# A change to a kernel

A Trainium2 kernel in Tile for eight cores. Each change is traced through the code before it is run; then its result is given, and at the end why.

## The inputs

From the reference program:

~~~python
kernel_name = 'mk_cond_resid_d4_seqx_r2_b9a6c9'
~~~

The reference program's inputs, by name, type and shape, before any split over the cores:

~~~text
x: bfloat16 [128, 128, 2048]
cond_128: bfloat16 [128, 128]
fside_S_0: bfloat16 [128]
L0_cond_weight: bfloat16 [128, 32, 9]
L0_cond_c_weight: bfloat16 [128, 128]
L1_cond_W0: bfloat16 [128, 128]
L1_cond_b0: bfloat16 [128]
L1_cond_W1: bfloat16 [128, 128]
L1_cond_b1: bfloat16 [128]
L1_cond_W2: bfloat16 [128, 8]
L1_cond_b2: bfloat16 [8]
L1_cond_weight: bfloat16 [8, 128, 128, 1]
L1_cond_bias_k: bfloat16 [8, 128]
L2_cond_W0: bfloat16 [128, 128]
L2_cond_b0: bfloat16 [128]
L2_cond_W1: bfloat16 [128, 128]
L2_cond_b1: bfloat16 [128]
L2_cond_W2: bfloat16 [128, 8]
L2_cond_b2: bfloat16 [8]
L2_cond_weight: bfloat16 [8, 128, 128, 1]
L2_cond_bias_k: bfloat16 [8, 128]
L3_cond_weight: bfloat16 [128, 32, 9]
L3_cond_c_weight: bfloat16 [128, 128]
~~~

## The kernel

This version passes the check below.

~~~python
from contextlib import ExitStack
from concourse import bass, mybir
from concourse.libnrt import ArmIdentity, get_dma_mask_from_physical
from concourse.masks import make_identity
NB = 18
NSLOT = 4
NRING = 9
NARMS = 128
L = 2048
H = L // 4
BF = mybir.dt.bfloat16
F32 = mybir.dt.float32
ACTF = mybir.ActivationFunctionType
ALU = mybir.AluOpType
AX = mybir.AxisListType
ET = mybir.EngineType
def input_shard_spec():
    return {}
def _routes():
    arms = [ArmIdentity(k, n=NARMS) for k in range(NARMS)]
    return {a.logical: a for a in arms}
def kernel(tc, ins, outs):
    nc = tc.nc
    out = outs[0]
    x = ins["x"]
    with ExitStack() as es:
        pool = es.enter_context(tc.tile_pool(name="keep", bufs=1))
        pbig = es.enter_context(tc.tile_pool(name="pbig", bufs=6, space=bass.MemoryType.PSUM))
        psml = es.enter_context(tc.tile_pool(name="psml", bufs=2, space=bass.MemoryType.PSUM))
        def ps_small(shape, dt, name):
            return psml.tile(shape, dt, name=name, tag="psml")
        def pbig_tile(name, shape=(128, H), dt=F32):
            return pbig.tile(list(shape), dt, name=name, tag="pbig")
        def sb(name, shape, dt=BF, tag=None):
            return pool.tile(shape, dt, name=name, tag=tag or name)
        def pair(name, shape, dt=BF):
            return [sb(f"{name}{i}", shape, dt) for i in range(2)]
        rbuf = sb("rbuf", [128, NSLOT, 7, L])
        o_ring = [sb(f"o{i}", [128, L]) for i in range(NRING)]
        xn = pair("xn", [128, L])
        X_t = pair("X", [128, 4, 514])
        P_t = pair("P", [128, 4, 514])
        y_t = pair("y", [128, 4, H])
        acc_t = pair("acc", [128, 128], F32)
        acc_odd = sb("acc_odd", [128, 128], F32)
        m0_t = pair("m0", [128, 128])
        m1_t = pair("m1", [128, 128])
        MT_t = pair("MT", [128, 128])
        bm_t = pair("bm", [128, 4], F32)
        ident = sb("ident", [128, 128])
        cond = sb("cond", [128, 128])
        W0 = pair("W0", [128, 128])
        W1 = pair("W1", [128, 128])
        W2 = sb("W2", [128, 2, 8])
        brow = sb("brow", [1, 5, 128])
        b2row = sb("b2row", [1, 2, 8])
        bk = sb("bk", [16, 2, 128])
        wn = pair("wn", [128, 32, 9])
        wp = pair("wp", [128, 16, 32])
        cw = pair("cw", [128, 128])
        wk = pair("wk", [128, 8, 128])
        w2T = sb("w2T", [128, 8, 128])
        Wt = pair("Wt", [128, 12, 128])
        onesb = sb("onesb", [16, 128])
        warm = sb("warm", [1, 8], F32)
        S = sb("S", [128, 4, 32])
        G = sb("G", [128, 4], F32)
        condT = sb("condT", [128, NB])
        bias = sb("bias", [128, 2, NB], F32)
        ex = sb("ex", [128, 2, 2, 8], F32)
        att = sb("att", [128, 2, NB, 8], F32)
        rs = sb("rs", [128, 2, 2], F32)
        bkT = sb("bkT", [128, 2, 8], F32)
        NR = NB - 2
        bv = sb("bv", [128, 2, 2], F32)
        b1v = sb("b1v", [128, NB])
        b2rep = sb("b2rep", [128, 4, NB], F32)
        dg = o_ring[NRING - 1][:].rearrange("p (i k c) -> p i k c", i=2, k=8)
        zeros = o_ring[0]
        ident_sq = ident[:, 0:128]
        def x_at(r):
            return o_ring[r + 3] if r in (2, 3) else xn[r % 2]
        def load_x(r, p, lo=0, hi=L):
            b = p * 2 + r if r < 2 else p * 16 + (r - 2)
            nc.sync.dma_start(
                out=x_at(r)[:, lo:hi], in_=x[bass.ds(b, 1), :, lo:hi].rearrange("o c l -> (o c) l")
            )
        def slot(r):
            return r if r < NRING else 2 + (r - NRING) % (NRING - 2)
        def load_wk(i):
            nc.sync.dma_start(
                out=wk[i][:],
                in_=ins[f"L{i + 1}_cond_weight"][:, :, :, :].rearrange("k o i u -> o k (i u)"),
            )
        phys = _routes()
        mid, edge, head = H // 2, H // 2 + 16, H // 2 + 32
        es.enter_context(tc.manual_schedule())
        nc.vector.memset(zeros[:, 0:128], 0.0)
        nc.vector.memset(bk[:], 0.0)
        nc.scalar.dma_start(out=cond[:], in_=ins["cond_128"][:, :])
        nc.scalar.activation(warm[:], zeros[0:1, 0:8], ACTF.Gelu)
        nc.sync.dma_start(out=wn[0][:], in_=ins["L0_cond_weight"][:, :, :])
        for i in (0, 1):
            nc.scalar.dma_start(out=W0[i][:], in_=ins[f"L{i + 1}_cond_W0"][:, :])
        for i in (0, 1):
            nc.gpsimd.dma_start(out=brow[:, i, :], in_=ins[f"L{i + 1}_cond_b0"][:].unsqueeze(0))
        make_identity(nc, ident_sq)
        for i in (0, 1):
            nc.gpsimd.dma_start(out=brow[:, 2 + i, :], in_=ins[f"L{i + 1}_cond_b1"][:].unsqueeze(0))
        for i in (0, 1):
            nc.gpsimd.dma_start(out=b2row[:, i, :], in_=ins[f"L{i + 1}_cond_b2"][:].unsqueeze(0))
        nc.gpsimd.dma_start(out=brow[:, 4, :], in_=ins["fside_S_0"][:].unsqueeze(0))
        for i in (0, 1):
            nc.gpsimd.dma_start(out=bk[8 * i : 8 * i + 8, i, :], in_=ins[f"L{i + 1}_cond_bias_k"][:, :])
        pid = nc.partition_id()
        load_x(0, pid, 0, 4 * head)
        for i in (0, 1):
            nc.sync.dma_start(out=W1[i][:], in_=ins[f"L{i + 1}_cond_W1"][:, :])
        for i in (0, 1):
            nc.sync.dma_start(out=W2[:, i, :], in_=ins[f"L{i + 1}_cond_W2"][:, :])
        for i, ln in ((0, "L0"), (1, "L3")):
            nc.sync.dma_start(out=cw[i][:], in_=ins[f"{ln}_cond_c_weight"][:, :])
        load_x(0, pid, 4 * head, L)
        load_wk(0)
        nc.sync.dma_start(out=wn[1][:], in_=ins["L3_cond_weight"][:, :, :])
        load_wk(1)
        load_x(1, pid)
        load_x(2, pid)
        load_x(3, pid)
        nc.vector.memset(onesb[:], 1.0)
        for w in wp:
            nc.vector.memset(w[:, 0:3, :], 0.0)
            nc.vector.memset(w[:, 12:16, :], 0.0)
        for P in X_t + P_t:
            nc.vector.memset(P[:, :, 0:1], 0.0)
            nc.vector.memset(P[:, :, 513:514], 0.0)
        nc.vector.memset(G[:], 0.0)
        for g in range(4):
            nc.vector.memset(G[32 * g : 32 * g + 32, g : g + 1], 1.0)
        def warm_pe(n):
            pz = pbig_tile("pz", (128, 128))
            for _ in range(n):
                nc.tensor.matmul(pz[:], lhsT=zeros[:, 0:128], rhs=zeros[:, 0:128], start=True, stop=True)
        def evac(eng, o, i, b=None):
            if eng == "A":
                if b is None:
                    nc.scalar.copy(o, i)
                else:
                    nc.scalar.activation(o, i, ACTF.Identity, bias=b)
            elif b is None:
                nc.vector.tensor_copy(o, i)
            else:
                nc.vector.tensor_scalar(o, i, b, None, op0=ALU.add)
        def wp_fill(i, eng):
            eng.tensor_copy(wp[i][:, 3:12, :], wn[i][:].rearrange("p c t -> p t c"))
            eng.tensor_tensor(wp[i][:, 7, :], wp[i][:, 7, :], S[:, 0, :], op=ALU.add)
        def conv_weights(i, engs, groups=(0, 4, 8)):
            for a in groups:
                pw = pbig_tile("pw", (128, 4, 128), BF)
                for b in range(4):
                    nc.tensor.transpose(
                        pw[:, b, :],
                        wp[i][:, a + b : a + b + 4, :].rearrange("p t c -> p (t c)"),
                        ident_sq,
                    )
                evac(engs[a // 4], Wt[i][:, a : a + 4, :], pw[:])
        cwT = sb("cwT", [128, 2, 128], tag="wn0")
        def conv_bias_in():
            pc = ps_small([128, 2, 128], BF, "pc")
            for i in (0, 1):
                nc.tensor.transpose(pc[:, i, :], cw[i][:], ident_sq)
            nc.vector.tensor_copy(cwT[:], pc[:])
        def conv_bias():
            pb = ps_small([128, 2, NB], F32, "pb")
            for i in (0, 1):
                nc.tensor.matmul(pb[:, i, :], lhsT=cwT[:, i, :], rhs=condT[:], start=True, stop=False)
                nc.tensor.matmul(
                    pb[:, i, :], lhsT=brow[:, 4, :], rhs=onesb[0:1, 0:NB], start=False, stop=True
                )
            return pb
        def mlp(W, rhs, rows, h):
            ph = ps_small([128, 2, NB], F32, "ph")
            for i in (0, 1):
                nc.tensor.matmul(ph[:, i, :], lhsT=W[i][:], rhs=rhs(i), start=True, stop=False)
                nc.tensor.matmul(
                    ph[:, i, :], lhsT=brow[:, rows + i, :], rhs=onesb[0:1, 0:NB], start=False, stop=True
                )
            nc.scalar.activation(h[:], ph[:], ACTF.Gelu)
        def softmax_first(lg):
            v = lg[:, 0:32].rearrange("p (i r k) -> p i r k", i=2, r=2)
            mx = sb("mx", [128, 2, 2], F32)
            d = sb("d", [128, 2, 2, 8], F32)
            bb = sb("bb", [128, 2, 8], F32)
            nc.vector.tensor_copy(bb[:], lg[:, 32:48].rearrange("p (i k) -> p i k", i=2))
            nc.vector.tensor_tensor(
                d[:], v, bb[:].unsqueeze(2).broadcast_to([128, 2, 2, 8]), op=ALU.add
            )
            nc.vector.tensor_reduce(mx[:], d[:], axis=AX.X, op=ALU.max)
            nc.vector.tensor_tensor(
                d[:], d[:], mx[:].unsqueeze(3).broadcast_to([128, 2, 2, 8]), op=ALU.subtract
            )
            nc.scalar.activation(ex[:, :, 0:2, :], d[:], ACTF.Exp)
        def normalise_first(between):
            sm = sb("sm", [128, 2, 2], F32, tag="mx")
            nc.vector.tensor_reduce(sm[:], ex[:, :, 0:2, :], axis=AX.X, op=ALU.add)
            between[0]()
            nc.vector.reciprocal(rs[:], sm[:])
            between[1]()
            nc.vector.tensor_tensor(
                att[:, :, 0:2, :],
                ex[:, :, 0:2, :],
                rs[:].unsqueeze(3).broadcast_to([128, 2, 2, 8]),
                op=ALU.mult,
            )
        def mix_bias_first(one, two):
            pr = sb("pr", [128, 2, 2, 8], F32, tag="d")
            nc.vector.tensor_tensor(
                pr[:],
                att[:, :, 0:2, :],
                bkT[:].unsqueeze(2).broadcast_to([128, 2, 2, 8]),
                op=ALU.mult,
            )
            one()
            nc.vector.tensor_reduce(bv[:, :, 0:2], pr[:], axis=AX.X, op=ALU.add)
            two()
            return mix_bias_rows(bv[:], 0, 2)
        def mix_bias_rows(src, r0, n):
            nc.vector.tensor_copy(b1v[:, r0 : r0 + n], src[:, 0, :])
            gb = sb(f"gb{r0}", [128, 4, n])
            nc.vector.tensor_tensor(
                gb[:],
                G[:].unsqueeze(2).broadcast_to([128, 4, n]),
                src[:, 1, :].unsqueeze(1).broadcast_to([128, 4, n]),
                op=ALU.mult,
            )
            return gb
        def mix_bias_mm(gb, r0, n):
            p4 = ps_small([128, 4, n], F32, "p4")
            nc.tensor.matmul(p4[:], lhsT=S[:].rearrange("p a b -> p (a b)"), rhs=gb[:], start=True, stop=True)
            nc.vector.tensor_copy(b2rep[:, :, r0 : r0 + n], p4[:])
        def logits_rest(lg):
            for i in (0, 1):
                o = lg[0:NR, 8 * i : 8 * i + 8]
                nc.tensor.matmul(o, lhsT=h2[:, i, 2:NB], rhs=W2[:, i, :], start=True, stop=False)
                nc.tensor.matmul(o, lhsT=onesb[0:1, 0:NR], rhs=b2row[:, i, :], start=False, stop=True)
        aT = sb("aT", [NR, 2, 8])
        def softmax_rest(lg):
            v = lg[0:NR, 0:16].rearrange("p (i k) -> p i k", i=2)
            mx = sb("mxr", [NR, 2], F32)
            d = sb("dr", [NR, 2, 8], F32)
            nc.vector.tensor_reduce(mx[:], v, axis=AX.X, op=ALU.max)
            nc.vector.tensor_tensor(d[:], v, mx[:].unsqueeze(2).broadcast_to([NR, 2, 8]), op=ALU.subtract)
            nc.scalar.activation(d[:], d[:], ACTF.Exp)
            return d
        def normalise_rest(d, between=()):
            def step(n):
                if n < len(between):
                    between[n]()
            sm = sb("smr", [NR, 2], F32, tag="mxr")
            nc.vector.tensor_reduce(sm[:], d[:], axis=AX.X, op=ALU.add)
            step(0)
            rc = sb("rcr", [NR, 2], F32)
            nc.vector.reciprocal(rc[:], sm[:])
            step(1)
            nc.vector.tensor_tensor(aT[:], d[:], rc[:].unsqueeze(2).broadcast_to([NR, 2, 8]), op=ALU.mult)
            step(2)
            big = sb("big", [NR, 2, NR, 8])
            nc.vector.tensor_tensor(
                big[:],
                aT[:].unsqueeze(2).broadcast_to([NR, 2, NR, 8]),
                ident[0:NR, 0:NR].unsqueeze(1).unsqueeze(3).broadcast_to([NR, 2, NR, 8]),
                op=ALU.mult,
            )
            return big
        def spread_rest(big):
            prep = ps_small([128, 2, NR, 8], F32, "prep")
            nc.tensor.matmul(prep[:], lhsT=onesb[0:NR, :], rhs=big[:], start=True, stop=True)
            nc.vector.tensor_copy(att[:, :, 2:NB, :], prep[:])
        atT = sb("atT", [16, NR])
        def spread_bias():
            pat = ps_small([16, NR], BF, "pat")
            nc.tensor.transpose(pat[:], aT[:].rearrange("p i k -> p (i k)"), ident[0:NR, 0:NR])
            nc.vector.tensor_copy(atT[:], pat[:])
        def mix_bias_rest(atT):
            pbv = ps_small([128, 2, NR], F32, "pbv")
            for i in (0, 1):
                nc.tensor.matmul(pbv[:, i, :], lhsT=bk[:, i, :], rhs=atT[:], start=True, stop=True)
            return mix_bias_rows(pbv[:], 2, NR)
        def mats_bias_mm(r, o):
            for g in range(4):
                for j in range(4):
                    nc.tensor.matmul(
                        o[32 * j : 32 * j + 32, g : g + 1],
                        lhsT=m1_t[r % 2][:, 32 * g : 32 * g + 32],
                        rhs=b1v[:, r : r + 1],
                        start=True,
                        stop=True,
                    )
        def mats_mm(r, between=None):
            m0, m1, MT, bm = m0_t[r % 2], m1_t[r % 2], MT_t[r % 2], bm_t[r % 2]
            pm = ps_small([128, 132], F32, "pm")
            nc.tensor.matmul(pm[:, 0:128], lhsT=m0[:, 0:128], rhs=m1[:], start=True, stop=True)
            if between is None:
                mats_bias_mm(r, pm[:, 128:132])
                nc.scalar.copy(MT[:], pm[:, 0:128])
                nc.vector.tensor_tensor(bm[:], pm[:, 128:132], b2rep[:, :, r], op=ALU.add)
            else:
                nc.scalar.copy(MT[:], pm[:, 0:128])
                between()
                pmb = pbig_tile("pmb", (128, 4))
                mats_bias_mm(r, pmb[:])
                nc.vector.tensor_tensor(bm[:], pmb[:], b2rep[:, :, r], op=ALU.add)
        def stt_ops(r):
            ops = []
            for k in range(8):
                for i, w in ((0, wk[0]), (1, w2T)):
                    m = (m0_t, m1_t)[i][r % 2][:, 0:128]
                    acc = acc_t[i]
                    def op(i=i, k=k, w=w, m=m, acc=acc):
                        nc.vector.scalar_tensor_tensor(
                            m if k == 7 else acc[:],
                            w[:, k, :],
                            att[:, i, r, k : k + 1],
                            ident_sq if k == 0 else acc[:],
                            op0=ALU.mult,
                            op1=ALU.add,
                        )
                    ops.append(op)
            return ops
        queue = []
        def pop(n):
            for _ in range(min(n, len(queue))):
                queue.pop(0)()
        def poly_g(r, g, eng, lo=0, hi=H):
            ps = pbig_tile("psx")
            xv = x_at(r)[:].rearrange("p (m j) -> p j m", j=4)
            for j in range(4):
                nc.tensor.matmul(
                    ps[32 * j : 32 * j + 32, 0 : hi - lo],
                    lhsT=ident[:, 32 * g : 32 * g + 32],
                    rhs=xv[:, j, lo:hi],
                    start=True,
                    stop=True,
                )
            evac(eng, X_t[r % 2][:, g, 1 + lo : 1 + hi], ps[:, 0 : hi - lo])
        def conv_jp(i, r, jp, eng, lo=0, hi=H, between=None):
            src = (X_t, P_t)[i][r % 2]
            if i == 0:
                dst = y_t[r % 2][:, jp, lo:hi]
            else:
                dst = o_ring[slot(r)][:].rearrange("p (m j) -> p m j", j=4)[:, lo:hi, jp]
            ps = pbig_tile("psc")
            for s in range(3):
                for g in range(4):
                    nc.tensor.matmul(
                        ps[32 * g : 32 * g + 32, 0 : hi - lo],
                        lhsT=Wt[i][:, 4 * s - jp + 3, 32 * g : 32 * g + 32],
                        rhs=src[:, g, s + lo : s + hi],
                        start=s == 0,
                        stop=s == 2,
                    )
            if between is not None:
                between()
            evac(eng, dst, ps[:, 0 : hi - lo], bias[:, i, r : r + 1])
        def mix_g(r, g, eng, lo=0, hi=H):
            y, MT, bm = y_t[r % 2], MT_t[r % 2], bm_t[r % 2]
            ps = pbig_tile("psm")
            for j in range(4):
                nc.tensor.matmul(
                    ps[32 * j : 32 * j + 32, 0 : hi - lo],
                    lhsT=MT[:, 32 * g : 32 * g + 32],
                    rhs=y[:, j, lo:hi],
                    start=True,
                    stop=True,
                )
            evac(eng, P_t[r % 2][:, g, 1 + lo : 1 + hi], ps[:, 0 : hi - lo], bm[:, g : g + 1])
        def body(r, hi):
            def conv_in(jps):
                if r + 1 < hi:
                    for jp in jps:
                        conv_jp(0, r + 1, jp, "ADAA"[jp])
            for g in range(4):
                mix_g(r, g, "ADAA"[g])
                if g == 1:
                    pop(5)
            conv_in((0, 1))
            pop(3)
            for jp in range(4):
                conv_jp(1, r, jp, "ADAA"[jp])
                if jp == 1:
                    pop(5)
            conv_in((2,))
            pop(16)
            conv_in((3,))
            if r + 1 < hi:
                mats_mm(r + 1)
            if r + 2 < hi:
                for g in range(4):
                    poly_g(r + 2, g, "ADAA"[g])
                if r + 4 < hi:
                    load_x(r + 4, pid)
                queue.extend(stt_ops(r + 2))
        def body_half(r):
            for g in range(4):
                mix_g(r, g, "ADAD"[g])
            pop(3)
            conv_jp(0, r + 1, 0, "A")
            for lo in (0, mid):
                for jp in range(4):
                    conv_jp(1, r, jp, "AADA"[jp], lo, lo + mid)
                    if jp == 1:
                        pop(4)
            pop(16)
            for jp in range(1, 4):
                conv_jp(0, r + 1, jp, "ADAA"[jp])
            mats_mm(r + 1)
            for g in range(4):
                poly_g(r + 2, g, "ADAA"[g])
            load_x(r + 4, pid)
            queue.extend(stt_ops(r + 2))
        warm_pe(13)
        for g in range(4):
            q = slice(32 * g, 32 * g + 32)
            nc.vector.tensor_copy(S[q, :, :], ident[q, q].unsqueeze(1).broadcast_to([32, 4, 32]))
        wp_fill(0, nc.vector)
        pt = ps_small([128, 128], BF, "pt")
        nc.tensor.transpose(pt[:], cond[:], ident_sq)
        nc.vector.tensor_copy(condT[:, 0:2], pt[:, bass.ds(pid * 2, 2)])
        nc.vector.tensor_copy(condT[:, 2:NB], pt[:, bass.ds(pid * 16, 16)])
        warm_pe(5)
        h1 = sb("h1", [128, 2, NB])
        h2 = sb("h2", [128, 2, NB])
        lo0, lo1, lo2, lo3 = (0, head), (0, edge), (0, edge), (0, mid)
        hi0, hi1, hi2, hi3 = (head, H), (edge, H), (edge, H), (mid, H)
        def P(r, w, engs, gs=range(4)):
            for g in gs:
                poly_g(r, g, engs[g], *w)
        def C(r, w, engs, jps=range(4)):
            for jp in jps:
                conv_jp(0, r, jp, engs[jp], *w)
        def M(r, w, engs):
            for g in range(4):
                mix_g(r, g, engs[g], *w)
        def V(r, w, engs, at=None):
            for jp in range(4):
                conv_jp(1, r, jp, engs[jp], *w)
                if at and jp in at:
                    at[jp]()
        conv_weights(0, "D", (0,))
        mlp(W0, lambda i: condT[:], 0, h1)
        conv_weights(0, "-D", (4,))
        P(0, lo0, "AD", (0, 1))
        mlp(W1, lambda i: h1[:, i, :], 2, h2)
        nc.scalar.activation(warm[:], onesb[0:1, 0:8], ACTF.Exp)
        conv_weights(0, "--D", (8,))
        lg = ps_small([128, 48], F32, "lg")
        first = lg[:, 0:32].rearrange("p (i r k) -> p i r k", i=2, r=2)
        for i in (0, 1):
            for r in (0, 1):
                nc.tensor.matmul(
                    first[:, i, r, :],
                    lhsT=h2[:, i, r : r + 1].broadcast_to([128, 128]),
                    rhs=W2[:, i, :],
                    start=True,
                    stop=True,
                )
        nc.tensor.matmul(
            lg[:, 32:48], lhsT=onesb[0:1, :], rhs=b2row[:].rearrange("p i k -> p (i k)"), start=True, stop=True
        )
        softmax_first(lg)
        conv_bias_in()
        P(0, lo0, "--DA", (2, 3))
        P(0, hi0, "AAAA")
        pb = conv_bias()
        halves = [(i, k) for i in (0, 1) for k in range(8)]
        def diag(sel, eng, r=0, dst=dg):
            for i, k in sel:
                e = ex[:, i, r, k : k + 1]
                o = dst[:, i, k, :] if r == 0 else dst[:, k, :]
                if eng == "A":
                    nc.scalar.activation(o, ident_sq, ACTF.Copy, scale=e)
                else:
                    v = nc.vector if eng == "D" else nc.gpsimd
                    v.tensor_scalar(o, ident_sq, e, None, op0=ALU.mult)
        diag(halves[14:16], "P")
        wp_fill(1, nc.gpsimd)
        diag(halves[13:14], "P")
        tmp = o_ring[NRING - 2][:, 0:1024].rearrange("p (k c) -> p k c", k=8)
        nc.gpsimd.tensor_tensor(
            tmp, wk[0][:], ex[:, 0, 1, :].unsqueeze(2).broadcast_to([128, 8, 128]), op=ALU.mult
        )
        nc.gpsimd.tensor_tensor(tmp[:, 0:4], tmp[:, 0:4], tmp[:, 4:8], op=ALU.add)
        nc.gpsimd.tensor_tensor(tmp[:, 0:2], tmp[:, 0:2], tmp[:, 2:4], op=ALU.add)
        nc.gpsimd.tensor_tensor(acc_t[0][:], tmp[:, 0], tmp[:, 1], op=ALU.add)
        diag(halves[0:3], "D")
        nc.vector.tensor_copy(bias[:], pb[:])
        diag(halves[3:9], "D")
        C(0, lo1, "AAAA")
        paa = ps_small([128, 128], F32, "paa")
        for k in range(8):
            nc.tensor.matmul(paa[:], lhsT=dg[:, 0, k, :], rhs=wk[0][:, k, :], start=k == 0, stop=k == 7)
        pk = ps_small([128, 16], F32, "pk")
        for i in (0, 1):
            nc.tensor.matmul(pk[:], lhsT=bk[:, i, :], rhs=ident[0:16, 0:16], start=i == 0, stop=i == 1)
        normalise_first([lambda k=k: diag(halves[k : k + 1], "D") for k in (9, 10)])
        diag(halves[11:13], "D")
        def fold(pa, i, r, m):
            nc.vector.scalar_tensor_tensor(
                m[:, 0:128], pa[:], rs[:, i, r : r + 1], ident_sq, op0=ALU.mult, op1=ALU.add
            )
        fold(paa, 0, 0, m0_t[0])
        nc.vector.tensor_copy(bkT[:], pk[:].rearrange("p (i k) -> p i k", i=2))
        pab = pbig_tile("pab", (128, 128))
        for k in range(8):
            nc.tensor.matmul(pab[:], lhsT=wk[1][:, k, :], rhs=dg[:, 1, k, :], start=k == 0, stop=k == 7)
        gb0 = mix_bias_first(lambda: fold(pab, 1, 0, m1_t[0]), lambda: None)
        conv_weights(1, "AD", (0, 4))
        def fill():
            conv_weights(1, "--A", (8,))
            mix_bias_mm(gb0, 0, 2)
        mats_mm(0, fill)
        q, qe = mid // 2, mid // 2 + 16
        M(0, (0, qe), "ADAD")
        M(0, (qe, edge), "ADAD")
        lg2 = ps_small([128, 16], F32, "lg2")
        logits_rest(lg2)
        V(0, (0, q), "ADAD")
        dr = softmax_rest(lg2)
        V(0, (q, mid), "ADAD")
        C(0, hi1, "ADAD")
        big = normalise_rest(dr)
        for a in (0, 4):
            pw = pbig_tile("pw2", (128, 4, 128), BF)
            for b in range(4):
                nc.tensor.transpose(pw[:, b, :], wk[1][:, a + b, :], ident_sq)
            evac("DA"[a // 4], w2T[:, a : a + 4, :], pw[:])
        M(0, hi2, "ADAD")
        P(1, lo0, "AAAA")
        nc.vector.scalar_tensor_tensor(
            m0_t[1][:, 0:128], acc_t[0][:], rs[:, 0, 1:2], ident_sq, op0=ALU.mult, op1=ALU.add
        )
        def second_op(k):
            acc = (acc_t[1], acc_odd)[k % 2]
            a1 = att[:, 1, 1, k : k + 1]
            if k == 1:
                nc.vector.tensor_scalar(acc[:], w2T[:, k, :], a1, None, op0=ALU.mult)
            else:
                nc.vector.scalar_tensor_tensor(
                    acc[:], w2T[:, k, :], a1, ident_sq if k == 0 else acc[:], op0=ALU.mult, op1=ALU.add
                )
        for k in range(3):
            second_op(k)
        second_op(3)
        V(0, (mid, mid + q), "AADA", {2: lambda: [second_op(k) for k in range(4, 6)]})
        V(0, (mid + q, H), "AADA", {2: lambda: [second_op(k) for k in range(6, 8)]})
        spread_rest(big)
        spread_bias()
        nc.vector.tensor_tensor(m1_t[1][:, 0:128], acc_t[1][:], acc_odd[:], op=ALU.add)
        queue.extend(stt_ops(2))
        def half_round(r, fill):
            C(r, lo1, "AAAA")
            pop(16 if r > 1 else 2)
            mats_mm(r)
            if r > 1:
                queue.extend(stt_ops(r + 1))
            fill[0]()
            M(r, lo2, "ADAD")
            pop(2)
            C(r, hi1, "AA", (0, 1))
            pop(1)
            if r == 1:
                V(r, (0, q), "AADA", {1: lambda: pop(1)})
                V(r, (q, mid), "AADA", {3: lambda: pop(2)})
            else:
                V(r, lo3, "AADA", {1: lambda: pop(1), 3: lambda: pop(2)})
            C(r, hi1, "--AA", (2, 3))
            fill[1]()
            M(r, hi2, "ADAD")
            pop(2)
            fill[2]()
            V(r, hi3, "AADA", {1: lambda: pop(2), 3: lambda: pop(2)})
        ctx = {}
        half_round(
            1,
            [
                lambda: P(1, hi0, "AADA"),
                lambda: (ctx.update(gb=mix_bias_rest(atT)), P(2, (0, H), "A", (0,))),
                lambda: (mix_bias_mm(ctx["gb"], 2, NR), P(2, (0, H), "-ADA", (1, 2, 3))),
            ],
        )
        nsem = 7 * NSLOT + NSLOT + 1 + 7 * 8
        with tc.collective(replica_groups=[list(range(8))], shared_outs=[rbuf[:]], sems=nsem) as cc:
            recv = [cc.sems[7 * k : 7 * k + 7] for k in range(NSLOT)]
            credit = cc.sems[7 * NSLOT : 8 * NSLOT]
            done = cc.sems[8 * NSLOT]
            early = cc.sems[8 * NSLOT + 1 :]
            npart = [4, 4, 2, 2, 2, 2]
            pre = [early[7 * k : 7 * k + 7] for k in range(8)]
            def parts(r):
                n = npart[r] if r < 6 else 1
                k = sum(m - 1 for m in npart[: r % NSLOT])
                sems = pre[k : k + n - 1] + [recv[r % NSLOT]]
                return [(slice(i * L // n, (i + 1) * L // n), sems[i]) for i in range(n)]
            def exchange(lo, hi, first, last):
                for arm in tc.SwitchCoreId(engines=[ET.Pool, ET.SP], n=NARMS):
                    rank = arm.logical % 8
                    base = arm.logical - rank
                    root = phys[base]
                    if rank != 0:
                        mask = get_dma_mask_from_physical(int(arm), int(root))
                        for r in range(lo, hi):
                            s = r % NSLOT
                            if r >= NSLOT:
                                cc.wait_inc(credit[s], 1, block_collective=True)
                            for c, sems in parts(r):
                                cc.remote_dma(
                                    rbuf[:, s, rank - 1, c],
                                    o_ring[slot(r)][:, c],
                                    remote_sem=sems[rank - 1],
                                    pid=root.pa.pnc,
                                    routing_id=root.pa.rid,
                                    dma_engine_mask=mask,
                                )
                        continue
                    peers = [phys[base + p] for p in range(1, 8)]
                    incs = [bin(get_dma_mask_from_physical(int(q), int(arm))).count("1") for q in peers]
                    sent = 0
                    for r in range(first, last):
                        s = r % NSLOT
                        for c, sems in parts(r):
                            if r < 2:
                                nc.sync.dma_start(out=out[r, :, c], in_=o_ring[r][:, c])
                            for p in range(1, 8):
                                b = 2 * p + r if r < 2 else 16 * p + r - 2
                                cc.wait_inc(sems[p - 1], incs[p - 1], acquire=[rbuf[:, s, p - 1, c]])
                                nc.sync.dma_start(out=out[b, :, c], in_=rbuf[:, s, p - 1, c])
                        if r + NSLOT < NB:
                            for p, q in enumerate(peers):
                                m = get_dma_mask_from_physical(int(arm), int(q))
                                cc.remote_sem_update(
                                    credit[s],
                                    pid=q.pa.pnc,
                                    routing_id=q.pa.rid,
                                    dma_engine_mask=m & -m,
                                    release=[rbuf[:, s, p, :]],
                                    local_sem=done,
                                )
                                sent += 1
                    if sent:
                        cc.wait_inc(done, sent, block_collective=True)
            cut = NRING
            with tc.If(pid > 0):
                load_x(4, pid)
                load_x(5, pid)
                half_round(
                    2,
                    [
                        lambda: None,
                        lambda: P(3, (0, H), "A", (0,)),
                        lambda: P(3, (0, H), "-ADA", (1, 2, 3)),
                    ],
                )
                C(3, (0, H), "AA", (0, 1))
                pop(16)
                mats_mm(3)
                C(3, (0, H), "--DA", (2, 3))
                P(4, (0, H), "ADAA")
                load_x(6, pid)
                queue.extend(stt_ops(4))
                for r in range(3, 6):
                    body_half(r)
                for r in range(6, cut):
                    body(r, NB)
            exchange(0, cut, 0, 0)
            last = cut + NRING - 2
            with tc.If(pid > 0):
                for r in range(cut, last):
                    body(r, NB)
            exchange(cut, last, 0, 0)
            with tc.If(pid > 0):
                for r in range(last, NB):
                    body(r, NB)
            exchange(last, NB, 0, NB)
~~~

## The check

Each version is built for the chip and then run in the instruction-level simulator with its race detector on. The run must end, and the outputs must be finite and agree with the reference within bounds. A version can fail by a data race, a semaphore race, a deadlock, NaN or inf, wrong values, a read of memory that it has not written, or a refusal by the build. The simulator fills memory that was never written with NaN and refuses most reads of bytes that still belong to an earlier tile. Tile gives a tile its slot at its first write; tiles of one tag take their slots in the order in which the code first writes them, while other ready work may be reordered; a deadlock over slots is found when the kernel is built.

## Change 1, to the kernel above

~~~diff
--- before.py
+++ after.py
@@ -126,7 +126,6 @@
         load_wk(1)
         load_x(1, pid)
         load_x(2, pid)
-        load_x(3, pid)
         nc.vector.memset(onesb[:], 1.0)
         for w in wp:
             nc.vector.memset(w[:, 0:3, :], 0.0)
@@ -482,6 +481,10 @@
                 else:
                     v = nc.vector if eng == "D" else nc.gpsimd
                     v.tensor_scalar(o, ident_sq, e, None, op0=ALU.mult)
+        nsem = 7 * NSLOT + NSLOT + 1 + 35
+        cc = es.enter_context(
+            tc.collective(replica_groups=[list(range(8))], shared_outs=[rbuf[:]], sems=nsem)
+        )
         diag(halves[14:16], "P")
         wp_fill(1, nc.gpsimd)
         diag(halves[13:14], "P")
@@ -521,14 +524,14 @@
         mats_mm(0, fill)
         q, qe = mid // 2, mid // 2 + 16
         M(0, (0, qe), "ADAD")
-        M(0, (qe, edge), "ADAD")
         lg2 = ps_small([128, 16], F32, "lg2")
         logits_rest(lg2)
+        C(0, hi1, "A", (0,))
         V(0, (0, q), "ADAD")
-        dr = softmax_rest(lg2)
+        M(0, (qe, edge), "ADAD")
+        C(0, hi1, "-AD", (1, 2))
         V(0, (q, mid), "ADAD")
-        C(0, hi1, "ADAD")
-        big = normalise_rest(dr)
+        C(0, hi1, "---A", (3,))
         for a in (0, 4):
             pw = pbig_tile("pw2", (128, 4, 128), BF)
             for b in range(4):
@@ -551,133 +554,142 @@
         for k in range(3):
             second_op(k)
         second_op(3)
-        V(0, (mid, mid + q), "AADA", {2: lambda: [second_op(k) for k in range(4, 6)]})
-        V(0, (mid + q, H), "AADA", {2: lambda: [second_op(k) for k in range(6, 8)]})
-        spread_rest(big)
-        spread_bias()
+        V(0, hi3, "AADA", {2: lambda: [second_op(k) for k in range(4, 8)]})
         nc.vector.tensor_tensor(m1_t[1][:, 0:128], acc_t[1][:], acc_odd[:], op=ALU.add)
+        big = normalise_rest(softmax_rest(lg2))
         queue.extend(stt_ops(2))
         def half_round(r, fill):
             C(r, lo1, "AAAA")
-            pop(16 if r > 1 else 2)
+            pop(16 if r > 1 else 0)
             mats_mm(r)
             if r > 1:
                 queue.extend(stt_ops(r + 1))
             fill[0]()
             M(r, lo2, "ADAD")
             pop(2)
+            fill[1]()
             C(r, hi1, "AA", (0, 1))
             pop(1)
-            if r == 1:
-                V(r, (0, q), "AADA", {1: lambda: pop(1)})
-                V(r, (q, mid), "AADA", {3: lambda: pop(2)})
-            else:
-                V(r, lo3, "AADA", {1: lambda: pop(1), 3: lambda: pop(2)})
+            V(r, lo3, "AADA", {1: lambda: pop(1), 3: lambda: pop(2)})
             C(r, hi1, "--AA", (2, 3))
-            fill[1]()
+            fill[2]()
             M(r, hi2, "ADAD")
             pop(2)
-            fill[2]()
+            fill[3]()
             V(r, hi3, "AADA", {1: lambda: pop(2), 3: lambda: pop(2)})
         ctx = {}
         half_round(
             1,
             [
-                lambda: P(1, hi0, "AADA"),
+                lambda: (P(1, hi0, "AA", (0, 1)), spread_rest(big), spread_bias()),
+                lambda: P(1, hi0, "--DA", (2, 3)),
                 lambda: (ctx.update(gb=mix_bias_rest(atT)), P(2, (0, H), "A", (0,))),
                 lambda: (mix_bias_mm(ctx["gb"], 2, NR), P(2, (0, H), "-ADA", (1, 2, 3))),
             ],
         )
-        nsem = 7 * NSLOT + NSLOT + 1 + 7 * 8
-        with tc.collective(replica_groups=[list(range(8))], shared_outs=[rbuf[:]], sems=nsem) as cc:
-            recv = [cc.sems[7 * k : 7 * k + 7] for k in range(NSLOT)]
-            credit = cc.sems[7 * NSLOT : 8 * NSLOT]
-            done = cc.sems[8 * NSLOT]
-            early = cc.sems[8 * NSLOT + 1 :]
-            npart = [4, 4, 2, 2, 2, 2]
-            pre = [early[7 * k : 7 * k + 7] for k in range(8)]
-            def parts(r):
-                n = npart[r] if r < 6 else 1
-                k = sum(m - 1 for m in npart[: r % NSLOT])
-                sems = pre[k : k + n - 1] + [recv[r % NSLOT]]
-                return [(slice(i * L // n, (i + 1) * L // n), sems[i]) for i in range(n)]
-            def exchange(lo, hi, first, last):
-                for arm in tc.SwitchCoreId(engines=[ET.Pool, ET.SP], n=NARMS):
-                    rank = arm.logical % 8
-                    base = arm.logical - rank
-                    root = phys[base]
-                    if rank != 0:
-                        mask = get_dma_mask_from_physical(int(arm), int(root))
-                        for r in range(lo, hi):
-                            s = r % NSLOT
-                            if r >= NSLOT:
-                                cc.wait_inc(credit[s], 1, block_collective=True)
-                            for c, sems in parts(r):
-                                cc.remote_dma(
-                                    rbuf[:, s, rank - 1, c],
-                                    o_ring[slot(r)][:, c],
-                                    remote_sem=sems[rank - 1],
-                                    pid=root.pa.pnc,
-                                    routing_id=root.pa.rid,
-                                    dma_engine_mask=mask,
-                                )
-                        continue
-                    peers = [phys[base + p] for p in range(1, 8)]
-                    incs = [bin(get_dma_mask_from_physical(int(q), int(arm))).count("1") for q in peers]
-                    sent = 0
-                    for r in range(first, last):
+        recv = [cc.sems[7 * k : 7 * k + 7] for k in range(NSLOT)]
+        credit = cc.sems[7 * NSLOT : 8 * NSLOT]
+        done = cc.sems[8 * NSLOT]
+        early = cc.sems[8 * NSLOT + 1 :]
+        pre = [early[7 * k : 7 * k + 7] for k in range(5)]
+        cols = [slice(0, L // 2), slice(L // 2, L)]
+        qcols = [slice(0, L // 4), slice(L // 4, L // 2)]
+        def parts(r):
+            s = r % NSLOT
+            if r == 0:
+                return [(qcols[0], pre[0]), (qcols[1], pre[4]), (cols[1], recv[0])]
+            if r < 6:
+                return [(cols[0], pre[s]), (cols[1], recv[s])]
+            return [(slice(0, L), recv[s])]
+        def stores(r):
+            if r > 0:
+                return [(p, c, [sems]) for c, sems in parts(r) for p in range(r > 1, 8)]
+            a, b, h = parts(0)
+            first = [(p, c, [sems]) for c, sems in (a, b) for p in range(4)]
+            rest = [(p, cols[0], [a[1], b[1]]) for p in range(4, 8)]
+            return first + rest + [(p, h[0], [h[1]]) for p in range(8)]
+        def exchange(lo, hi, first, last):
+            for arm in tc.SwitchCoreId(engines=[ET.Pool, ET.SP], n=NARMS):
+                rank = arm.logical % 8
+                base = arm.logical - rank
+                root = phys[base]
+                if rank != 0:
+                    mask = get_dma_mask_from_physical(int(arm), int(root))
+                    for r in range(lo, hi):
                         s = r % NSLOT
+                        if r >= NSLOT:
+                            cc.wait_inc(credit[s], 1, block_collective=True)
                         for c, sems in parts(r):
-                            if r < 2:
-                                nc.sync.dma_start(out=out[r, :, c], in_=o_ring[r][:, c])
-                            for p in range(1, 8):
-                                b = 2 * p + r if r < 2 else 16 * p + r - 2
-                                cc.wait_inc(sems[p - 1], incs[p - 1], acquire=[rbuf[:, s, p - 1, c]])
-                                nc.sync.dma_start(out=out[b, :, c], in_=rbuf[:, s, p - 1, c])
-                        if r + NSLOT < NB:
-                            for p, q in enumerate(peers):
-                                m = get_dma_mask_from_physical(int(arm), int(q))
-                                cc.remote_sem_update(
-                                    credit[s],
-                                    pid=q.pa.pnc,
-                                    routing_id=q.pa.rid,
-                                    dma_engine_mask=m & -m,
-                                    release=[rbuf[:, s, p, :]],
-                                    local_sem=done,
-                                )
-                                sent += 1
-                    if sent:
-                        cc.wait_inc(done, sent, block_collective=True)
-            cut = NRING
-            with tc.If(pid > 0):
-                load_x(4, pid)
-                load_x(5, pid)
+                            cc.remote_dma(
+                                rbuf[:, s, rank - 1, c],
+                                o_ring[slot(r)][:, c],
+                                remote_sem=sems[rank - 1],
+                                pid=root.pa.pnc,
+                                routing_id=root.pa.rid,
+                                dma_engine_mask=mask,
+                            )
+                    continue
+                peers = [phys[base + p] for p in range(1, 8)]
+                incs = [bin(get_dma_mask_from_physical(int(q), int(arm))).count("1") for q in peers]
+                sent = 0
+                for r in range(first, last):
+                    s = r % NSLOT
+                    for p, c, sems in stores(r):
+                        if p == 0:
+                            nc.sync.dma_start(out=out[r, :, c], in_=o_ring[r][:, c])
+                            continue
+                        b = 2 * p + r if r < 2 else 16 * p + r - 2
+                        for sem in sems:
+                            cc.wait_inc(sem[p - 1], incs[p - 1], acquire=[rbuf[:, s, p - 1, c]])
+                        nc.sync.dma_start(out=out[b, :, c], in_=rbuf[:, s, p - 1, c])
+                    if r + NSLOT < NB:
+                        for p, q in enumerate(peers):
+                            m = get_dma_mask_from_physical(int(arm), int(q))
+                            cc.remote_sem_update(
+                                credit[s],
+                                pid=q.pa.pnc,
+                                routing_id=q.pa.rid,
+                                dma_engine_mask=m & -m,
+                                release=[rbuf[:, s, p, :]],
+                                local_sem=done,
+                            )
+                            sent += 1
+                if sent:
+                    cc.wait_inc(done, sent, block_collective=True)
+        cut = NRING
+        with tc.If(pid > 0):
+            load_x(3, pid)
+            load_x(4, pid)
+            load_x(5, pid)
+            for r in (2, 3):
                 half_round(
-                    2,
+                    r,
                     [
+                        lambda: P(r + 1, (0, H), "A", (0,)),
                         lambda: None,
-                        lambda: P(3, (0, H), "A", (0,)),
-                        lambda: P(3, (0, H), "-ADA", (1, 2, 3)),
+                        lambda: P(r + 1, (0, H), "-A", (1,)),
+                        lambda: P(r + 1, (0, H), "--DA", (2, 3)),
                     ],
                 )
-                C(3, (0, H), "AA", (0, 1))
-                pop(16)
-                mats_mm(3)
-                C(3, (0, H), "--DA", (2, 3))
-                P(4, (0, H), "ADAA")
-                load_x(6, pid)
-                queue.extend(stt_ops(4))
-                for r in range(3, 6):
-                    body_half(r)
-                for r in range(6, cut):
-                    body(r, NB)
-            exchange(0, cut, 0, 0)
-            last = cut + NRING - 2
-            with tc.If(pid > 0):
-                for r in range(cut, last):
-                    body(r, NB)
-            exchange(cut, last, 0, 0)
-            with tc.If(pid > 0):
-                for r in range(last, NB):
-                    body(r, NB)
-            exchange(last, NB, 0, NB)
+            load_x(6, pid)
+            C(4, (0, H), "AA", (0, 1))
+            pop(16)
+            mats_mm(4)
+            C(4, (0, H), "--DA", (2, 3))
+            P(5, (0, H), "ADAA")
+            load_x(7, pid)
+            queue.extend(stt_ops(5))
+            for r in range(4, 6):
+                body_half(r)
+            for r in range(6, cut):
+                body(r, NB)
+        exchange(0, cut, 0, 0)
+        last = cut + NRING - 2
+        with tc.If(pid > 0):
+            for r in range(cut, last):
+                body(r, NB)
+        exchange(cut, last, 0, 0)
+        with tc.If(pid > 0):
+            for r in range(last, NB):
+                body(r, NB)
+        exchange(last, NB, 0, NB)
~~~

### Trace

1. Hunks in order.
   - `load_x(3, pid)` leaves the preamble (o_ring[6]).
   - `tc.collective` opens before the first `diag`, with `nsem = 7*4+4+1+35 = 68`.
   - Round 0: `M(0,(qe,edge))` moves after `V(0,(0,q))`, and `C(0,hi1)` is split in three (P_t[0], y_t[0], pbig).
   - The softmax and normalise of `lg2` (psml) move past `V(0,hi3)`; the two V calls merge.
   - `half_round` takes four fills; `pop(0)` when r is 1.
   - `spread_rest` and `spread_bias` go into fill[0] of round 1.
   - `parts`/`stores` replace the old split; `pre` shrinks from 8 groups to 5.
   - Inside the If: `load_x(3)`, half_round for 2 and 3, lead-in for 4, `body_half` for 4 and 5.

2. Does x(3) arrive before its read? `x_at(3)` is o_ring[6]. Its only reader is `P(3,...)`, now called inside the same `tc.If(pid > 0)` as fills of half_round(2), after `load_x(3, pid)`. Rank 0 skips both. The next writer of o_ring[6] is conv_jp(1,6), far later. The load precedes its reader on every path.

3. Do round 0's numbers hold? mid=256, q=128, qe=144, edge=272, H=512.
   - `V(0,(0,q))` reads `src[:, g, s+lo : s+hi]`, columns 0..129. Column 0 is memset; `M(0,(0,qe))` writes columns 1..144.
   - `M(0,(qe,edge))` reads y 144..271, all four jp, from `C(0, lo1)` = (0,272). It writes columns 145..272, disjoint from the V before it.
   - `V(0,(q,mid))` reads columns 128..257, now present.
   - `C(0,hi1)` runs jp 0, then 1 and 2, then 3. Strings "A", "-AD", "---A" have letters at those positions.
   - `M(0,hi2)` follows jp 3 and covers y 272..511; `V(0,hi3)` reads columns 256..513, where 513 is memset.
   Every column has a writer earlier in the code.

4. Can psml (two slots) lose lg2 or lock up? First writes run: pm (mats_mm(0)), p4 in `fill`, lg2, then pm of mats_mm(1), prep, pat, pbv, p4. Between lg2's matmuls and `softmax_rest(lg2)` only pbig tiles appear. lg2 takes old pm's slot, which was read by `nc.scalar.copy(MT...)`. prep needs lg2's slot, whose last readers are the reduce and subtract in softmax_rest, issued earlier. pat needs the slot of pm(1), read by the MT copy and the bm add, both earlier. No circular wait.

5. Are att, b1v and b2rep ready for the queue? `queue.extend(stt_ops(2))` comes before spread_rest, so could an op pop too early? In half_round(1) the first call is pop(0); mats_mm(1) uses b1v/b2rep column 1 from the first bias pass; fill[0] runs spread_rest, writing `att[:, :, 2:NB, :]`; only then comes pop(2). b1v columns 2.. are written in fill[2] and b2rep columns 2.. in fill[3], both before mats_mm(2). atT is written in fill[0] and read in fill[2]. `big` and `aT` are made before half_round is called. Each is ahead of its reader.

6. Round 1's X: P(1,lo0) gives columns 1..288; C(1,lo1) reads to 273. fill[0] writes groups 0,1 of hi0 and fill[1] groups 2,3, both before `C(1,hi1)`. P(2) in fill[2], fill[3] overwrites X_t[0], whose last readers, C(0), are past.

7. The queue through rounds 2 to 6. half_round(2): pop(16) drains stt_ops(2), mats_mm(2), extend stt_ops(3). The pops that follow are 2+1+1+2+2+2+2 = 12; the other 4 drain at pop(16) in half_round(3), before mats_mm(3). stt_ops(4) likewise: 12, then `pop(16)` before mats_mm(4). stt_ops(5) drains in body_half(4), by its pops 3, 4, 4 and 16, before mats_mm(5). m0_t[0], written at k=7 for round 4, was last read by mats_mm(2). Accumulators restart from `ident_sq` at k=0, so one round's remainder never mixes with the next. The merged second_op list runs 4..7 in order and the acc_t[1]+acc_odd add follows it.

8. Do the lambdas over r bind properly? They use the kernel's r, and half_round calls them within the same iteration: P(3) when r is 2, P(4) when 3. P(4) reads xn[0] from load_x(4) and writes X_t[0] after C(2) ended. load_x(6) overwrites xn[0] after P(4). P(5) reads xn[1]; load_x(7) follows; body_half(4) computes P(6) and loads x(8); body_half(5) computes P(7) and loads x(9); body(6) computes P(8) and loads x(10). No index is skipped.

9. Semaphores. recv takes 0..27, credit 28..31, done 32, early 33..67 = 35 = five groups of 7. Round 0 uses pre[0], pre[4], recv[0]; rounds 1..3 use pre[s], recv[s]; round 4 reuses pre[0], recv[0]; round 5 pre[1], recv[1]. Can round 4's increment meet round 0's wait? The sender waits `credit[0]` before round 4, and the root sends it after that peer's own stores in stores(0), for which that peer's a, b and h have been waited. Round 17 is the last, slot 1, with no credit due. Credits go out for r 0..13 and are taken for 4..17: 14 each.

10. stores(0): p 0..3 get both quarters, p 4..7 get one half, then all eight get the last half: each row complete. For p 4..7 the loop waits a and then b, with `acquire=[rbuf[:, s, p - 1, c]]` over the whole half. Does the first acquire claim bytes not yet landed? It names a range larger than that semaphore's DMA, but the store is issued only after both waits, and the Trainium skill's DMA page says the completed semaphore count is what shows data has landed. The two together cover columns 0..1023. stores(1) starts at p=0 and stores(2) at p=1, so out[0] and out[1] are stored by rank 0.

11. Opening the collective early: rbuf is touched by nothing local except the root's stores, and compute already ran inside the collective before. `enter_context` after manual_schedule makes it exit first, as with the nested `with`. Sends remain in the exchanges, after o_ring is written. What entry emits is not printed; peers all run that line outside any If, so none can be left waiting by a branch.

12. Weighing: columns, slots, pops, credits and indices all agree. The riskiest new access is the root's half-width store for p 4..7 fed by two semaphores; `for sem in sems` closes it by waiting on both before the store. Unseen collective entry code is the remaining doubt. The forecast is a pass.

Verdict before the run: it passes the check (chance of passing: 80 in 100).

### Result

The version passed the check.

## Why change 1 passed

A near version read memory that it had not written, or went out of bounds:

~~~text
concourse.bass_interp.WorkerFailure: Worker process crashed during simulation: 1 (exit code 1), 2 (exit code 1), 3 (exit code 1), 4 (exit code 1), 5 (exit code 1), 6 (exit code 1), 7 (exit code 1), 8 (exit code 1)
Worker 1 raised RuntimeError: Attempt to read data for sbuf tensor att_160 (id: 63) accessed memory that's uninitialized
(The other workers' errors are in this exception's `raised`, and on stderr.)
~~~

From that version to this one:

~~~diff
--- before.py
+++ after.py
@@ -561,5 +561,5 @@
         def half_round(r, fill):
             C(r, lo1, "AAAA")
-            pop(16 if r > 1 else 2)
+            pop(16 if r > 1 else 0)
             mats_mm(r)
             if r > 1:
~~~

The place where this could most easily have broken is the fill of `att` rows 2 to 17. `queue.extend(stt_ops(2))` stands before `half_round(1, ...)`, and each queued op reads `att[:, i, r, k : k + 1]` with r = 2. Those rows have one writer, `nc.vector.tensor_copy(att[:, :, 2:NB, :], prep[:])` in `spread_rest`, which this change moves into the first fill of round 1.

In `half_round` the first pop stands before `mats_mm(r)` and `fill[0]()`. With `pop(16 if r > 1 else 0)` nothing leaves the queue there in round 1. The first ops leave at `pop(2)` after `M(r, lo2, "ADAD")`, when `spread_rest(big)` has already been written in code order.

The near version differs only in this line, with 2 in place of 0. Its two ops, k = 0 for i = 0 and i = 1, read `att` at row 2 before any write. The message names `att_160` as uninitialized in worker 1, and workers 1 to 8 crashed. It does not print the row, but rows 0 and 1 are written earlier by `normalise_first`, so the code leaves row 2. In the kernel before the change `pop(2)` was safe, because `spread_rest(big)` ran before `queue.extend(stt_ops(2))`.

The deciding rule, no read before the first write, comes from the check and the message.

The trace in hindsight. Step 5 decided it: it asks whether an op could pop too early and closes on `pop(0)`, then `fill[0]`, then `pop(2)`, which is the line separating the near version. No conclusion in the trace is false, but two wordings are loose. The "first call" in step 5 is the first pop, since `C(r, lo1, "AAAA")` runs before it. Steps 10 and 12 say that the loop waits before the store: `cc.wait_inc` without `block_collective=True` only declares the count, and it is the store, reading the bytes named in `acquire=`, that is held until both counts are in. Step 7's count of 12 pops with 4 left agrees with the code, and so do step 1's 68 semaphores and step 9's 14 credits. The weighing in step 12 ranked the half-width store as riskiest; the run shows that the pop was a real edge, while the store came out clean. Step 11 rested partly on the unprinted collective entry code; the pass settles that doubt for the simulator, and no chip run is shown.

To carry over. When a producer moves into a later callback while its consumers sit in a queue drained by counts, check every pop that runs before that callback, including the first one of the first round.
